# A change to a kernel

A Trainium2 kernel in raw Bass. Each change is traced through the code before it is run; then its result is given, and at the end why.

## The inputs

The reference program's inputs, by name, type and shape:

~~~text
L0_attn_X: float32 [8, 512, 256]
L0_attn_Wq: float32 [256, 1024]
L0_attn_Wk: float32 [256, 256]
L0_attn_Wv: float32 [256, 256]
L0_attn_Wpost: float32 [1024, 256]
L0_ffn_gate_w: float32 [64, 256]
L0_ffn_gate_bias: float32 [64]
L0_ffn_w_gate: float32 [64, 256, 128]
L0_ffn_w_up: float32 [64, 256, 128]
L0_ffn_w_down: float32 [64, 128, 256]
L1_attn_ln_g: float32 [256]
L1_attn_ln_b: float32 [256]
L1_attn_W_in: float32 [1024, 256]
L1_attn_W_x: float32 [96, 512]
L1_attn_W_dt: float32 [512, 64]
L1_attn_b_dt: float32 [512]
L1_attn_W_out: float32 [256, 512]
L1_attn_conv_w: float32 [512, 1, 4]
L1_attn_conv_b: float32 [512]
L1_attn_A_log: float32 [512, 16]
L1_attn_D_param: float32 [512]
L1_attn_alpha: float32 [1]
L1_ffn_W_in: float32 [2040, 256]
L1_ffn_b_in: float32 [2040]
L1_ffn_W_out: float32 [256, 2040]
~~~

## The kernel

This version passes the check below. Parts that the changes do not touch are left out, as marked.

~~~python
import concourse.bass as bass
from concourse import mybir
from contextlib import ExitStack
import numpy as np
NB, SEQ, DM = 8, 512, 256
P = 128
TILES = SEQ // P
NT = NB * TILES
KC = DM // P
HEADS, GROUPS, HD = 16, 4, 64
HPG = HEADS // GROUPS
EXPERTS, EG, TOPG, TOPK, CAP = 64, 8, 4, 8, 256
# ... lines 13 to 16 left out
ROW = DM + EXPERTS
LOW, HIGH = 16, CAP // 16
PER_GROUP = P // HIGH
BLOCKS = EXPERTS * CAP // P
DI, DS, DTR, DCONV = 512, 16, 64, 4
CB = DI // P
TREES, DEPTH = 8, 7
# ... lines 24 to 31 stand in the diff
RING_S_ATT, RING_P, RING_STAT = 3, 4, 4
LAG_EXP, LAG_T, LAG_AV, LAG_RAN = 1, 2, 4, 5
PAIRS, PAIR_STEPS = HEADS // 2, 2 * TILES
RING_X, RING_E, RING_H = 6, 5, 4
# ... lines 36 to 50 stand in the diff
    def wait_ge(self, sem, value):
        if value > self.seen.get(sem.name, 0):
            self.engine.wait_ge(sem, value)
            self.seen[sem.name] = value
class Parts:
# ... lines 56 to 58 left out
    def first(self, b): pass
    def first_end(self): pass
    def ssm_weights(self): pass
# ... lines 62 to 98 left out
    def ssm_xs(self, b, cb): pass
    def ssm_xd(self, b): pass
    def ssm_half(self, b): pass
    def ssm_bc(self, b): pass
# ... lines 103 to 111 stand in the diff
    def ssm_sig(self, b, cb): pass
    def ssm_gate(self, b, cb): pass
    def ssm_pre(self, b): pass
    def ssm_out(self, b, pair): pass
    def ssm_fin(self, b, i): pass
# ... lines 117 to 119 left out
def in_order(E):
    def attention(b):
# ... lines 122 to 150 left out
    def trees(b):
# ... lines 152 to 154 left out
        for r in range(TREES + 2):
            if 0 <= r - READY_AT < 2 and b + 2 < NB:
                E.att_ready(b + 2, r - READY_AT)
            E.tree_a(b, r)
            yield 3.0 if r < TREES else 0.4
            E.tree_b(b, r)
            yield 3.0 if r >= 2 else 0.4
        E.tree_o(b)
# ... lines 163 to 169 stand in the diff
                E.att_ready(b, half)
        for b in range(NB + 2):
            if b < NB:
                yield from attention(b)
                done["attention"] = b + 1
            if b >= 1 and b - 1 < NB:
                while done["normed"] < b:
# ... lines 177 to 185 left out
    def fill(units):
        owed[0] += units
        while owed[0] > 0:
            took = next(filler, None)
            if not took:
                owed[0] = 0.0
                return
            owed[0] -= took
# ... lines 194 to 196 left out
    def gathers():
        for b in range(1, NB):
# ... lines 199 to 201 left out
            for n in range(TILES * TOPK):
                E.cmb_step(b, n)
                done["gathered"] = b + (n == TILES * TOPK - 1)
                yield True
    gathering = gathers()
    def gather_until(count):
        while done["gathered"] < count:
# ... lines 209 to 215 stand in the diff
            yield 0
        done["gated"] = b + 1
        E.cmb_stats(b)
        yield 0
        E.cmb_rsqrt(b)
        yield 0
        for half in range(2):
            E.cmb_norm(b, half)
            yield 0
        done["normed"] = b + 1
        E.ssm_stats(b)
        yield 0
        E.ssm_rsqrt(b)
        yield 0
# ... lines 230 to 249 stand in the diff
            yield 0.5
            E.ssm_scale(b, c)
            yield 0
        for cb in range(CB):
# ... lines 254 to 266 left out
        yield 0
        E.ssm_xd(b)
        yield 1.7
# ... lines 270 to 277 stand in the diff
            yield 1.7
            E.ssm_sig(b, cb)
            yield 0
# ... lines 281 to 283 left out
        for pair in range(TILES // 2):
            E.ssm_out(b, pair)
            yield 3.4
            for i in (2 * pair, 2 * pair + 1):
                E.ssm_fin(b, i)
            yield 0
# ... lines 290 to 311 stand in the diff
            if k == LOAD_AT:
                E.cmb_load(b + 1)
            if k == HEAD_AT:
                fill_until("attention", b + 2)
                fill_until("begun", b + 1)
                gather_until(b + 2)
            if k >= HEAD_AT:
                next(ahead, 0)
        return work
    def run(g):
        for _ in g:
# ... lines 323 to 333 left out
    def first(b):
# ... lines 335 to 340 left out
        E.first(b)
        yield 1.5
    E.loads()
    for b in range(2):
        E.att_load(b)
# ... lines 346 to 352 stand in the diff
            E.first_end()
        if b % 2:
            together(routing(b // 2 - 1), (filler, ATTENTION_PER_ROUTING))
# ... lines 356 to 361 stand in the diff
    for n in range(TILES * TOPK):
        E.cmb_step(0, n)
        fill(FILL_PER_COMBINE)
    fill_until("attention", 1)
    for _ in inputs(0):
        fill(FILL_PER_HEAD)
        next(gathering)
# ... lines 369 to 379 stand in the diff
            fill(units / 2)
        run(sides)
    for g in range(NB * SCAN, NB * SCAN + LAG_SUM):
        E.ssm_step(g)
        E.ssm_mid(g)
    fill_until("trees", NB)
    run(tail(NB - 1))
    E.end()
def build_program(nc, X, Wq, Wk, Wv, Wpost, gateT, gate_bias, w_gate, w_up, w_down, ln_gb, WinT, WxT, WdtT,
# ... lines 389 to 393 left out
    def sem(name):
        return ctx.enter_context(nc.semaphore(name))
    def sems(name, n):
        return [sem(f"{name}{i}") for i in range(n)]
    def sb(name, shape, dt=fp32):
        return ctx.enter_context(nc.sbuf_tensor(name, shape, dt))
# ... lines 400 to 402 left out
    bc_dram = nc.dram_tensor("bc_dram", [NB, 2 * DS, SEQ], fp32, kind="Internal").ap()
# ... lines 404 to 409 left out
    chan_sb = sb("chan_sb", [P, CB, DCONV + 3])
    A_sb = sb("A_sb", [P, CB, DS])
# ... lines 412 to 417 left out
    WinT_sb = sb("WinT_sb", [P, KC, 2 * DI])
# ... lines 419 to 429 left out
    PT = sb("PT", [P, RING_P, TILES, P])
    AT = sb("AT", [P, HEADS // 2, SEQ])
    negmax = sb("negmax", [P, RING_STAT])
    rowsum, rowrec, rowinv = sb("rowsum", [P, 2, PAIR_STEPS]), sb("rowrec", [P, PAIR_STEPS]), sb("rowinv", [P, PAIR_STEPS, HD])
    inv_bc = sb("inv_bc", [P, SEQ])
    acc_sb = sb("acc_sb", [P, TILES, DM])
    x1 = sb("x1", [P, 2, TILES, DM])
# ... lines 437 to 443 stand in the diff
    arena = sb("arena", [P, ARENA])
    at = [0]
    def part_of_arena(name, *dims, base=None):
        n = int(np.prod(dims))
        if base is not None:
            at[0] = base
        v = arena[:, at[0]:at[0] + n]
        if len(dims) == 2:
            v = v.rearrange("p (a b) -> p a b", b=dims[1])
        elif len(dims) == 3:
            v = v.rearrange("p (a b c) -> p a b c", b=dims[1], c=dims[2])
        at[0] += n
# ... lines 456 to 465 stand in the diff
    xn_all = part_of_arena("xn_all", NT, DM, base=0)
    RT = [part_of_arena(f"route{i}", NT, EXPERTS) for i in range(5)]
    gw_sb = part_of_arena("gw", KC, EXPERTS)
    bias_sb, base_sb, glt_sb = part_of_arena("bias", EXPERTS), part_of_arena("base", EXPERTS), part_of_arena("glt", EG, EG)
    tab_const, tab_short = part_of_arena("tab_const", 2 * LOW + 3 + PER_GROUP), part_of_arena("tab_short", LOW).bitcast(bf16)
    tab_id, tab_pair, tab_own = tab_const[:, 2 * LOW:2 * LOW + 1], tab_const[:, 2 * LOW + 1:2 * LOW + 3], tab_const[:, 2 * LOW + 3:]
    tab_f, tab_idx = part_of_arena("tab_f", BLOCKS // LOW, 2, LOW), part_of_arena("tab_idx", BLOCKS).bitcast(i32)
# ... lines 473 to 489 left out
    bank = [ctx.enter_context(nc.psum_tensor(f"bank{i}", [P, SEQ], fp32)) for i in range(8)]
    PROBT, AV, SIDE = 3, 4, 5
    PROJ = PROBT
    K_LEAD, Q_LEAD = 0, 1
    MA, MB = 6, 7
    DECAY = (MA, MB)
# ... lines 496 to 499 left out
    def whole(v):
        return v.rearrange("p a b -> p (a b)")
    x_in = sems("x_in", NB)
    w_first, w_small, w_att, w_ssm = sem("w_first"), sem("w_small"), sem("w_att"), sem("w_ssm")
    pool_const, dve_tri, dve_path, a_exp, a_ok = (sem(n) for n in ("pool_const", "dve_tri", "dve_path", "a_exp", "a_ok"))
    W_FIRST, W_SMALL, W_ATT, W_SSM = 16 * 5, 16 * 8, 16 * 7, 16 * 4
    dve_stats, pool_rsqrt = sem("dve_stats"), sem("pool_rsqrt")
# ... lines 507 to 512 left out
    first_norm, first_tr, first_xT, first_logits, first_scores = (sem("first_" + n) for n in ("norm", "tr", "xT", "logits", "scores"))
    x_att = sems("x_att", 2)
    (att_norm, att_tr, att_xT, att_vmm, att_v, att_kmm, att_qmm, att_k, att_q, att_scored, att_max, att_exp, att_inv,
     att_invmm, att_invbc, att_turned, att_pt, att_av, att_at, att_postmm, att_s) = (sem("att_" + n) for n in (
         "norm", "tr", "xT", "vmm", "v", "kmm", "qmm", "k", "q", "scored", "max", "exp", "inv",
         "invmm", "invbc", "turned", "pt", "av", "at", "postmm", "s"))
    routed, route_sel, route_pos, route_copied, route_weight, route_rank, route_idx = (sem(n) for n in (
        "routed", "route_sel", "route_pos", "route_copied", "route_weight", "route_rank", "route_idx"))
    rows_out, weights_out = sem("rows_out"), sem("weights_out")
    tab_ready, tab_high, tab_low, tab_ids, tab_mm, tab_step, tab_done = (sem("tab_" + n) for n in (
        "ready", "high", "low", "ids", "mm", "step", "done"))
    xe_zero, wg_step, wg_out, wy_in = sem("xe_zero"), sem("wg_step"), sem("wg_out"), sems("wy_in", 2)
    xe_in, we_in, y_out = sems("xe_in", RING_X), sems("we_in", RING_E), sems("y_out", 2)
    exp_turn, exp_xT, exp_wide, exp_gated, exp_silu, exp_hidden, exp_narrow, exp_y = (sem("exp_" + n) for n in (
        "turn", "xT", "wide", "gated", "silu", "hidden", "narrow", "y"))
    x_cmb, gathered, stored = sems("x_cmb", 2), sems("gathered", TILES), sems("stored", 2)
    cmb_zero, cmb_silu, cmb_gate, cmb_x1, x1_norm = (sem(n) for n in ("cmb_zero", "cmb_silu", "cmb_gate", "cmb_x1", "x1_norm"))
# ... lines 530 to 536 stand in the diff
             "norm", "tr", "h", "in", "conv", "xs", "xdmm", "xd", "dtmm", "abs", "max", "soft", "dt", "u",
             "base", "decay", "input", "scan", "c_pool", "c_dve", "resmm", "res", "gate", "outmm", "fin"))
    att_rec = sem("att_rec")
    ssm_pre = sem("ssm_pre")
    ssm_tanh, ssm_tap, ssm_sum = sem("ssm_tanh"), sem("ssm_tap"), sems("ssm_sum", 2)
    def attended(b):
        return min(b + 2, NB)
    def c_by_pool(g):
        return g % 2 == 0 and g // SCAN < NB - 2
    def c_pool_before(g):
        return sum(c_by_pool(i) for i in range(g))
# ... lines 548 to 559 stand in the diff
    @block.sync
    def _(sp):
        w = Gate(sp)
        def load_x(b):
            sp.dma_start(xn_all[:, b * TILES:(b + 1) * TILES, :], X[b].rearrange("(t p) d -> p t d", p=P)).then_inc(x_in[b], 16)
        class Sync(Parts):
            def loads(self):
                load_x(0)
                sp.dma_start(gw_sb, gateT.rearrange("(c p) e -> p c e", p=P)).then_inc(w_first, 16)
                sp.dma_start(bias_sb, broadcast(gate_bias, EXPERTS)).then_inc(w_first, 16)
                sp.dma_start(base_sb, broadcast(slot_base, EXPERTS)).then_inc(w_first, 16)
                sp.dma_start(glt_sb.rearrange("p a b -> p (a b)"), broadcast(glt, EG * EG)).then_inc(w_first, 16)
                sp.dma_start(tab_const, table_const).then_inc(w_first, 16)
                for dst, src in ((stage[:, 0:P], tri), (stage[0:INNER, P:3 * P], path), (need_sb[:, :], need), (ffn_b_sb[:, :], ffn_b),
                                 (ln_gb_sb[:, :, :], ln_gb), (chan_sb[:, :, :], chan), (A_sb[:, :, :], A_log), (alpha_sb[:, :], broadcast(alpha, 1))):
                    sp.dma_start(dst, src).then_inc(w_small, 16)
                for b in range(1, NB):
                    load_x(b)
            def first(self, b):
                w.wait_ge(first_norm, b + 1)
                sp.dma_start(rows[b * SEQ:(b + 1) * SEQ, 0:DM].rearrange("(t p) d -> p t d", p=P), xn_all[:, b * TILES:(b + 1) * TILES, :]).then_inc(rows_out, 16)
            def route(self, part, j):
# ... lines 582 to 584 left out
                w.wait_ge(route_weight, part + 1)
                sp.dma_start(rows[t0 * P:t1 * P, DM:ROW].rearrange("(t p) e -> p t e", p=P), scores[:, t0:t1, :]).then_inc(weights_out, 16)
            def att_load(self, b):
                if b >= 2:
                    w.wait_ge(cmb_x1, 2 * (b - 1))
                sp.dma_start(s_sb[:, b % 2], X[b].rearrange("(t p) d -> p t d", p=P)).then_inc(x_att[b % 2], 16)
            def fetch(self, n):
# ... lines 592 to 594 left out
                w.wait_ge(tab_mm, NT)
                w.wait_ge(exp_narrow, n - RING_E + 1)
                for j, src in enumerate((w_gate[n], w_up[n])):
                    sp.dma_start(we[:, r, j, :].rearrange("p (c i) -> p c i", c=KC), src.rearrange("(c p) i -> p c i", p=P)).then_inc(we_in[r], 16)
                sp.dma_start(we[:, r, 2, :], w_down[n]).then_inc(we_in[r], 16)
# ... lines 600 to 602 left out
            def exp_step(self, n):
# ... lines 604 to 606 left out
                if n % PER_GROUP == 0 and 0 <= g < EXPERTS // PER_GROUP:
                    w.wait_ge(wg_step, (PER_GROUP + 1) * (g + 1))
                    sp.dma_start(wg_dram[g].rearrange("(p l) -> p l", l=LOW), wg[:, g % 2, :]).then_inc(wg_out, 16)
                    w.wait_ge(wg_out, 16 * (g + 1))
                    w.wait_ge(exp_y, PER_GROUP * (g - 1))
                    sp.dma_start(wy[:, g % 2, :, :].rearrange("p a b -> p (a b)"), wg_dram[g].rearrange("(a p) -> p a", p=P), allow_slow_non_contiguous=True).then_inc(wy_in[g % 2], 16)
            def cmb_load(self, b):
                w.wait_ge(stored[b % 2], 16 * (b // 2))
                w.wait_ge(route_idx, PARTS)
                sp.dma_start(x1[:, b % 2, :, :], X[b].rearrange("(t p) d -> p t d", p=P)).then_inc(x_cmb[b % 2], 16)
            def tree_w(self, b, kind, r):
# ... lines 618 to 624 left out
                for half, m in enumerate((INNER, P)):
                    k, lo = 2 * (r % 2) + half, r * NODES + half * INNER
                    if kind == "in":
                        sp.dma_start(tree_in[k][:, :, 0:m], ffn_WinT[:, lo:lo + m].rearrange("(c p) n -> p c n", p=P)).then_inc(tree_in_w[r % 2], 16)
                    else:
                        sp.dma_start(tree_out[k][0:m, :], ffn_WoutT[lo:lo + m, :]).then_inc(tree_out_w[r % 2], 16)
# ... lines 631 to 637 left out
            def tree_b(self, b, r):
                if 2 <= r < TREES:
                    self.tree_w(b, "out", r)
# ... lines 641 to 663 stand in the diff
            def end(self):
                for i in range(2):
                    w.wait_ge(stored[i], 16 * NB // 2)
                w.wait_ge(bc_out, 16 * NB)
                w.wait_ge(rows_out, 16 * NB)
                w.wait_ge(weights_out, 16 * PARTS)
# ... lines 670 to 672 left out
    def _(act):
# ... lines 674 to 678 left out
        class Scalar(Parts):
            def loads(self):
                for c in range(KC):
                    for half in range(2):
                        dst = Wk_sb[:, c, :].rearrange("p (g t d) -> p g t d", t=2, d=HD)[:, :, half, :]
                        act.dma_start(dst, Wk[c * P:(c + 1) * P, :].rearrange("p (g d) -> p g d", d=HD)).then_inc(w_att, 16)
                for dst, src in ((Wq_sb, Wq), (Wv_sb, Wv), (Wpost_sb, Wpost)):
                    act.dma_start(dst[:, :, :], src.rearrange("(c p) n -> p c n", p=P)).then_inc(w_att, 16)
            def first_turn(self, b, c):
                w.wait_ge(first_tr, 2 * b + c + 1)
                w.wait_ge(first_logits, b - 1)
                act.copy(xT_first[b % 2][:, c, :], bank[SIDE][:, :]).then_inc(first_xT, 1)
            def first(self, b):
# ... lines 692 to 697 stand in the diff
            def table(self, t):
                t -= LAG_IDS
                if not 0 <= t < NT:
# ... lines 701 to 705 left out
                act.activation(ids[0], hot, ACT.Identity, scale=tab_id).then_inc(tab_ids, 1)
                act.activation(ids[1], hot, ACT.Copy, scale=float(t)).then_inc(tab_ids, 1)
            def a_const(self):
                w.wait_ge(w_small, W_SMALL)
                act.activation(A_sb[:, :, :], A_sb[:, :, :], ACT.Exp).then_inc(a_exp, 1)
            def att_ready(self, b, half):
                xa, first = s_sb[:, b % 2], slice(b * TILES, (b + 1) * TILES)
                w.wait_ge(pool_rsqrt, 2 * (stats_first(b) + 1))
                w.wait_ge(x_att[b % 2], 16 * (b // 2 + 1))
                normalise(half, xa, xa, stats0[:, first, 1], stats0[:, first, 2]).then_inc(att_norm, 1)
# ... lines 716 to 757 left out
            def att_step(self, b, n):
# ... lines 759 to 768 left out
                p, at = n // PAIR_STEPS, n % PAIR_STEPS
# ... lines 770 to 787 left out
            def exp_step(self, n):
                n -= LAG_WIDEN
                if 0 <= n < EXPERTS:
                    w.wait_ge(exp_wide, n + 1)
                    w.wait_ge(exp_hidden, n - 1)
                    w.wait_ge(weights_out, 16 * PARTS)
                    act.activation(sg[:, n % 2, :], bank[MB][:, 0:CAP], ACT.Tanh, scale=0.5).then_inc(exp_gated, 1)
                n -= LAG_NARROW - LAG_WIDEN
                if 0 <= n < EXPERTS:
                    w.wait_ge(exp_narrow, n + 1)
                    w.wait_ge(y_out[n % 2], 16 * (n // 2))
                    g, own = n // PER_GROUP, n % PER_GROUP
# ... lines 800 to 805 left out
            def cmb_silu(self, b):
                for i in range(TILES):
                    w.wait_ge(gathered[i], 16 * TOPK * (b + 1))
                act.activation(whole(acc_sb), whole(acc_sb), ACT.Silu).then_inc(cmb_silu, 1)
# ... lines 810 to 815 left out
            def tree_a(self, b, r):
                if r >= TREES:
                    return
                for half, m in enumerate((INNER, P)):
# ... lines 820 to 822 left out
                    act.activation(act_sb[0:m, k, :], bank[half][0:m, :], ACT.Silu,
                                   bias=ffn_b_sb[0:m, 2 * r + half:2 * r + half + 1]).then_inc(tree_act, 1)
            def tree_o(self, b):
                w.wait_ge(tree_proj, 2 * TREES * (b + 1))
                for c in range(KC):
                    act.copy(oT[:, c, :], bank[3 + c][:, :]).then_inc(tree_oT, 1)
# ... lines 829 to 836 stand in the diff
                act.activation(hT[:, b % 2, c, :], bank[SIDE][:, :], ACT.Identity, scale=ln_gb_sb[:, 0, c:c + 1],
                               bias=ln_gb_sb[:, 1, c:c + 1]).then_inc(ssm_h, 1)
            def ssm_tap(self, b, cb):
                w.wait_ge(ssm_in, CB * b + cb + 1)
                act.activation(xy[:, b % 2, cb, :], bank[SIDE][:, :], ACT.Identity, scale=chan_sb[:, cb, DCONV - 1:DCONV],
                               bias=chan_sb[:, cb, DCONV:DCONV + 1]).then_inc(ssm_tap, 1)
            def ssm_tanh(self, b, cb):
                w.wait_ge(ssm_conv, (DCONV - 1) * (CB * b + cb + 1))
                w.wait_ge(ssm_xs, CB * b + cb - 1)
                w.wait_ge(ssm_fin, 3 * TILES * (b - 1))
                act.activation(res_sb[:, cb % 2, :], xy[:, b % 2, cb, :], ACT.Tanh, scale=0.5).then_inc(ssm_tanh, 1)
            def ssm_half(self, b):
                w.wait_ge(ssm_xdmm, b + 1)
                w.wait_ge(ssm_dtmm, CB * b)
                w.wait_ge(bc_out, 16 * b)
# ... lines 852 to 869 stand in the diff
                    elif g >= 2:
# ... lines 871 to 881 stand in the diff
                w.wait_ge(ssm_resmm, CB * b + cb + 1)
                w.wait_ge(ssm_gate, 2 * (CB * b + cb - 1))
                w.wait_ge(ssm_fin, 3 * TILES * b)
                w.wait_ge(ssm_xs, CB * min(b + 2, NB))
                act.activation(res_sb[:, cb % 2, :], bank[SIDE][:, :], ACT.Tanh, scale=0.5).then_inc(ssm_res, 1)
# ... lines 887 to 891 left out
    def _(dve):
        w = Gate(dve)
        steps = [0]
        def statistics(call, src, mean_of, inv_of):
# ... lines 896 to 905 left out
            dve.tensor_scalar(rst[:, :], bag[:, :, 1], EPS, None, ALU.add).then_inc(dve_stats, 1)
            dve.tensor_scalar(mean_of, bag[:, :, 0], -1.0, None, ALU.mult).then_inc(dve_stats, 1)
        def normalise(dst, src, mean_of, inv_of):
            for i in range(TILES):
                ins = dve.tensor_scalar(dst[:, i, :], src[:, i, :], mean_of[:, i:i + 1], inv_of[:, i:i + 1], ALU.add, ALU.mult)
# ... lines 911 to 918 stand in the diff
            return [at[:, i * T * EXPERTS:(i + 1) * T * EXPERTS].rearrange("p (a b) -> p a b", b=EXPERTS) for i in range(2)]
        def R2_of(part):
            return RT[3][:, part * T:(part + 1) * T, :]
        def first_stats(b):
            return stats0[:, b * TILES:(b + 1) * TILES, 0], stats0[:, b * TILES:(b + 1) * TILES, 1]
        class Vector(Parts):
# ... lines 925 to 940 left out
            def a_const(self):
                w.wait_ge(a_exp, 1)
                dve.tensor_scalar(A_sb[:, :, :], A_sb[:, :, :], -1.0, None, ALU.mult).then_inc(a_ok, 1)
                dve.tensor_scalar(alpha_sb[:, :], alpha_sb[:, :], SILU_HALF * SILU_HALF, None, ALU.mult).then_inc(alpha_ok, 1)
            def att_step(self, b, n):
# ... lines 946 to 949 left out
                p, at = n // PAIR_STEPS - 1, n % PAIR_STEPS
                if p < 0:
                    return
                use = PAIRS * b + p
                if at == 1:
                    w.wait_ge(att_exp, PAIR_STEPS * (use + 1))
                    w.wait_ge(att_inv, use)
                    dve.reciprocal(rowrec[:, :], rowsum[:, p % 2, :]).then_inc(att_rec, 1)
                if at == LAG_AV:
                    w.wait_ge(att_av, TILES * (use + 1))
                    w.wait_ge(att_invbc, use + 1)
# ... lines 961 to 963 left out
                    dve.tensor_tensor(AT[:, p, :], bank[AV][:, :], inv_bc[:, :], ALU.mult).then_inc(att_at, 1)
# ... lines 965 to 1132 left out
            def weigh(self, n):
                g, l, r = n // PER_GROUP, 2 * (n % PER_GROUP), n % RING_X
                own = wide(tab_own, [[0, 2], [1, PER_GROUP]])
# ... lines 1136 to 1163 left out
            def cmb_gate(self, b, half):
                own = slice(TILES // 2 * half, TILES // 2 * (half + 1))
# ... lines 1166 to 1168 left out
                dve.tensor_tensor(acc, acc, whole(s_sb[:, b % 2, own]), ALU.mult).then_inc(cmb_gate, 1)
                w.wait_ge(cmb_gate, 2 * b + half + 1)
                w.wait_ge(x_cmb[b % 2], 16 * (b // 2 + 1))
                dve.tensor_tensor(x, x, acc, ALU.add).then_inc(cmb_x1, 1)
# ... lines 1173 to 1178 left out
            def tree_b(self, b, r):
                if r < TREES:
# ... lines 1181 to 1183 left out
                    dve.tensor_scalar(dec_sb[0:INNER, r % 2, :], bank[0][0:INNER, :], ffn_b_sb[0:INNER, 2 * r:2 * r + 1], 0.0,
                                      ALU.add, ALU.is_gt).then_inc(tree_dec, 1)
                if 1 <= r <= TREES:
                    self.mask(b, r - 1, 0)
            def mask(self, b, r, half):
# ... lines 1189 to 1194 left out
                dve.scalar_tensor_tensor(masked[k][0:m, :], bank[2][0:m, :], need_sb[0:m, half:half + 1], act_sb[0:m, k, :],
                                         ALU.is_ge, ALU.mult).then_inc(tree_mask, 1)
# ... lines 1197 to 1199 left out
            def tap(self, b, cb, j):
                y = xy[:, b % 2, cb, j:]
                at = (DCONV - 1) * (CB * b + cb)
                w.wait_ge(ssm_tap, CB * b + cb + 1)
                w.wait_ge(ssm_conv, at + j - 1)
                dve.scalar_tensor_tensor(y, bank[SIDE][:, 0:SEQ - j], chan_sb[:, cb, DCONV - 1 - j:DCONV - j], y, ALU.mult, ALU.add).then_inc(ssm_conv, 1)
# ... lines 1206 to 1208 left out
                self.tap(b, cb, 3)
            def ssm_xs(self, b, cb):
                x = xy[:, b % 2, cb, :]
                w.wait_ge(ssm_tanh, CB * b + cb + 1)
# ... lines 1213 to 1230 stand in the diff
                    v, decay = st_sb[:, m % RING_S, :], bank[DECAY[m % 2]][:, :]
                    w.wait_ge(ssm_decay, m + 1)
                    w.wait_ge(ssm_input, m + 1)
                    dve.tensor_tensor_scan(v if c_by_pool(m) else decay, decay, v, 0.0, ALU.mult, ALU.add).then_inc(ssm_scan, 1)
# ... lines 1235 to 1250 stand in the diff
                at = 3 * (TILES * b + i)
                w.wait_ge(ssm_pre, 2 * b + i // 2 + 1)
                w.wait_ge(ssm_outmm, TILES * b + i // 2 * 2 + 2)
                w.wait_ge(alpha_ok, 1)
# ... lines 1255 to 1261 stand in the diff
    @block.gpsimd
    def _(pool):
        w = Gate(pool)
        def rsqrt(call, mean_of, inv_of, off_of):
# ... lines 1266 to 1270 left out
            pool.tensor_tensor(off_of, mean_of, inv_of, ALU.mult).then_inc(pool_rsqrt, 1)
        class Pool(Parts):
# ... lines 1273 to 1281 left out
            def exp_step(self, n):
# ... lines 1283 to 1286 left out
                w.wait_ge(weights_out, 16 * PARTS)
# ... lines 1288 to 1293 left out
                for i in range(2):
                    pool.indirect_dma_start(xe[:, r, i, :], None, rows, bass.IndirectOffsetOnAxis(ap=tab_idx[:, 2 * n + i:2 * n + i + 1], axis=0),
                                            bounds_check=NT * P - 1, oob_is_err=False).then_inc(xe_in[r], 16)
            def cmb_step(self, b, n):
# ... lines 1298 to 1301 left out
                w.wait_ge(gathered[i], 16 * (b * TOPK + k))
                pool.indirect_dma_start(acc_sb[:, i, :], None, ybuf, bass.IndirectOffsetOnAxis(ap=slot_idx[:, b * TILES + i, k:k + 1], axis=0),
                                        bounds_check=SLOTS - 1, oob_is_err=False, compute_op=ALU.add).then_inc(gathered[i], 16)
            def cmb_rsqrt(self, b):
                rsqrt(stats_x1(b), *(lnm[:, b % 2, i, :] for i in (0, 1, 4)))
            def ssm_rsqrt(self, b):
# ... lines 1308 to 1335 stand in the diff
        w = Gate(pe)
        def turn(src, banks, done):
            w.wait_ge(pool_const, 2)
            for c in range(KC):
                for i in range(TILES):
                    ins = pe.transpose(bank[banks[c]][:, i * P:(i + 1) * P], src[:, i, c * P:(c + 1) * P], ident[:, :])
                ins.then_inc(done, 1)
        class Tensor(Parts):
# ... lines 1344 to 1351 left out
            def first(self, b):
# ... lines 1353 to 1398 left out
            def score(self, b, n):
                for m in (n, n + 1):
# ... lines 1401 to 1410 left out
                    own = slice(j * HD, (j + 1) * HD)
                    pe.matmul(bank[m % RING_S_ATT][:, :], Qp[own, p % 2, i * P:(i + 1) * P], Kp[own, p // 2 % 2, :], start=True, stop=True).then_inc(att_scored, 1)
            def turn_p(self, b, m):
                p, at = (m + LAG_T) // PAIR_STEPS, (m + LAG_T) % PAIR_STEPS
# ... lines 1415 to 1423 left out
            def values(self, b, m, chunks):
                p, i, _ = att_place(m)
# ... lines 1426 to 1444 left out
            def att_step(self, b, n):
                p, at = n // PAIR_STEPS, n % PAIR_STEPS
# ... lines 1447 to 1500 left out
            def exp_step(self, n):
# ... lines 1502 to 1511 left out
                if 0 <= n < EXPERTS:
                    r = n % RING_E
                    g, own = n // PER_GROUP, n % PER_GROUP
# ... lines 1515 to 1615 left out
            def ssm_dt(self, b, cb):
                w.wait_ge(ssm_xd, b + 1)
                if cb:
                    w.wait_ge(ssm_max, CB * b + cb)
                pe.matmul(bank[SIDE][:, :], WdtT_sb[:, cb * P:(cb + 1) * P], xd[0:DTR, :], start=True, stop=True).then_inc(ssm_dtmm, 1)
# ... lines 1621 to 1659 left out
    before = np.tril(np.ones((EG, EG), f), -1)
# ... lines 1661 to 1687 left out
~~~

## The check

Each version is built for the chip and then run in the instruction-level simulator with its race detector on. The run must end, and the outputs must be finite and agree with the reference within bounds. A version can fail by a data race, a semaphore race, a deadlock, NaN or inf, wrong values, a read of memory that it has not written, or a refusal by the build. The simulator fills memory that was never written with NaN and refuses most reads of bytes that still belong to an earlier tile. The race detector takes semaphore waits and drains, with what follows from them, as order. Queue order serves between TensorE's matmuls and transposes, except in the row-tile case below; on another engine it does not order a compute instruction's write after an earlier compute instruction's read, whatever the distance. It also counts as data races, when nothing orders them, two engines on one PSUM bank and 32-partition quadrant, reads included; two matmuls from different row tiles of one tiling mode into one bank and quadrant; and two Pool instructions in which different Q7 cores both read or both write the same 16 partitions, the cores being counted from each operand's start partition. A wait on an engine's compute instruction covers its earlier compute instructions. Most reads of SBUF or PSUM bytes last written under another tensor's name are refused, padding included.

## Change 1, to the kernel above

~~~diff
--- before.py
+++ after.py
@@ -24,8 +24,10 @@
 NODES = 2 ** (DEPTH + 1) - 1
 INNER = 2 ** DEPTH - 1
 PAIR_CB = 2
-HALF_SCAN = PAIR_CB * DS
-SCAN = CB // PAIR_CB * HALF_SCAN
+SCAN = CB * DS
+DT_SLOTS = 7
+SIZE_PARTS = ((0, 2), (2, 1), (3, 1))
+PART_OF = (0, 0, 1, 2)
 EPS = 1e-5
 ROUTE_TILES = SEQ // EXPERTS
 PARTS = NT // ROUTE_TILES
@@ -36,15 +38,15 @@
 LAG_IDS, LAG_SLOTS = 1, 2
 LAG_WIDEN = PER_GROUP + 1
 LAG_NARROW = LAG_WIDEN + 1
-RING_S, RING_BC, BC_AHEAD = 10, 4, 3
+RING_S, RING_BC = 10, 2
 LAG_SCAN, LAG_C, LAG_SUM = 1, 2, 3
-ARENA = 20992
+ARENA = 22016
 ATTENTION_PER_ROUTING, ATTENTION_PER_TABLE = 1.0, 1.0
 FILL_PER_FIRST, FILL_PER_EXPERTS, FILL_PER_COMBINE, FILL_PER_HEAD = 1.0, 0.2, 1.6, 1.2
 FILL_PER_STEP, FILL_PER_LAST = 3.65, 1.8
 BIG = 3.0e38
 GONE = 65536.0
-LOAD_AT, HEAD_AT, READY_AT = 22, 22, 4
+LOAD_AT, HEAD_AT, LAST_AT, READY_AT = 22, 22, 61, 4
 class Gate:
     def __init__(self, engine):
         self.engine, self.seen = engine, {}
@@ -103,9 +105,9 @@
     def ssm_dt(self, b, cb): pass
     def ssm_abs(self, b, cb): pass
     def ssm_max(self, b, cb): pass
-    def ssm_soft(self, b, half): pass
-    def ssm_u(self, b, half): pass
-    def ssm_d(self, b, half): pass
+    def ssm_soft(self, b, part): pass
+    def ssm_u(self, b, part): pass
+    def ssm_d(self, b, part): pass
     def ssm_step(self, g): pass
     def ssm_mid(self, g): pass
     def ssm_res(self, b, cb): pass
@@ -163,7 +165,7 @@
         yield 2.0
         E.tree_g(b)
         yield 2.0
-    done = {"attention": 0, "begun": 0, "trees": 0, "normed": 0, "gated": 0, "gathered": 0}
+    done = {"attention": 0, "begun": 0, "trees": 0, "normed": 0, "gated": 0, "gathered": 0, "sized": 0, "inputs": 0}
     def filling():
         for b in range(2):
             for half in range(2):
@@ -209,7 +211,7 @@
             next(gathering)
     def inputs(b):
         E.cmb_silu(b)
-        for _ in range(3):
+        for _ in range(2):
             yield 0
         for half in range(2):
             E.cmb_gate(b, half)
@@ -230,20 +232,26 @@
         for half in range(2):
             E.ssm_norm(b, half)
             yield 0
-    def step_sizes(b, half):
-        for cb in range(PAIR_CB * half, PAIR_CB * (half + 1)):
-            E.ssm_dt(b, cb)
-            yield 0.9
-            E.ssm_abs(b, cb)
-            E.ssm_max(b, cb)
-            yield 0
-    def state_inputs(b, half):
-        E.ssm_soft(b, half)
+    def step_size(b, cb):
+        E.ssm_dt(b, cb)
+        yield 0.9
+        E.ssm_abs(b, cb)
+        E.ssm_max(b, cb)
         yield 0
-        E.ssm_u(b, half)
-        yield 0
-        E.ssm_d(b, half)
-        yield 0
+        done["sized"] = CB * b + cb + 1
+    def state_inputs():
+        for b in range(NB):
+            for part, (first, count) in enumerate(SIZE_PARTS):
+                while done["sized"] < CB * b + first + count:
+                    yield False
+                E.ssm_soft(b, part)
+                yield True
+                E.ssm_u(b, part)
+                yield True
+                E.ssm_d(b, part)
+                done["inputs"] = b + (part == len(SIZE_PARTS) - 1)
+                yield True
+    preparing = state_inputs()
     def head(b):
         for c in range(KC):
             E.ssm_h(b, c)
@@ -270,8 +278,8 @@
         E.ssm_half(b)
         yield 0
         E.ssm_bc(b)
-        yield from step_sizes(b, 0)
-        yield from state_inputs(b, 0)
+        for cb in range(CB - 1):
+            yield from step_size(b, cb)
     def tail(b):
         for cb in range(CB):
             E.ssm_res(b, cb)
@@ -290,22 +298,23 @@
         yield 0
         E.ssm_store(b)
     def side(b):
-        yield from step_sizes(b, 1)
         if b >= 1:
             fill_until("trees", b)
             yield from tail(b - 1)
         if b + 1 < NB:
             while done["normed"] < b + 2:
                 yield 0
-            while side_waits[0]:
+            while at[0] < HEAD_AT + 12:
                 yield 0
             yield from head(b + 1)
-    side_waits = [False]
-    def beside(b, k, sides, second, ahead):
-        side_waits[0] = k < HEAD_AT + 12
+            while at[0] < LAST_AT:
+                yield 0
+            yield from step_size(b + 1, CB - 1)
+    at = [0]
+    def beside(b, k, sides, ahead):
+        at[0] = k
+        next(preparing, None)
         work = next(sides, 0)
-        if k >= 4:
-            next(second, 0)
         if b + 1 < NB:
             if k % 2 == 1 or k % 8 == 0:
                 next(gathering, None)
@@ -346,7 +355,6 @@
     E.first_stats(0)
     for b in range(2):
         run(first(b))
-    E.ssm_weights()
     for b in range(2, NB):
         together(first(b), (filler, FILL_PER_FIRST))
         if b == 2:
@@ -356,6 +364,7 @@
     together(routing(PARTS - 1), (filler, ATTENTION_PER_ROUTING))
     together(table(), (filler, ATTENTION_PER_TABLE))
     E.a_const()
+    E.ssm_weights()
     together(experts(), (filler, FILL_PER_EXPERTS))
     E.cmb_begin(0)
     E.cmb_load(0)
@@ -369,11 +378,17 @@
     for work in head(0):
         fill(FILL_PER_HEAD - work)
         next(gathering)
+    for work in step_size(0, CB - 1):
+        fill(FILL_PER_HEAD - work)
+        next(preparing)
+    while done["inputs"] < 1:
+        next(preparing)
+        fill(FILL_PER_HEAD)
     for b in range(NB):
-        sides, second, ahead = side(b), state_inputs(b, 1), inputs(b + 1)
+        sides, ahead = side(b), inputs(b + 1)
         for k in range(SCAN):
             E.ssm_step(b * SCAN + k)
-            work = beside(b, k, sides, second, ahead)
+            work = beside(b, k, sides, ahead)
             units = (FILL_PER_STEP if done["attention"] < NB else FILL_PER_LAST) - work
             fill(units / 2)
             E.ssm_mid(b * SCAN + k)
@@ -437,7 +452,7 @@
     xn1 = sb("xn1", [P, TILES, DM])
     bst, bag = sb("bst", [P, TILES, 6]), sb("bag", [P, TILES, 2])
     rst = sb("rst", [P, TILES])
-    g1 = sb("g1", [P, 2, TILES, DM])
+    g1 = sb("g1", [P, TILES, DM])
     lnm = sb("lnm", [P, 2, 6, TILES])
     tree_in = [v.rearrange("p (b c) -> p b c", c=P) for v in (V_sb[:, 0, :], V_sb[:, 1, :], xaT[:, 0, 0:DM], xaT[:, 0, DM:SEQ])]
     tree_out = [V_sb[:, 2, :], V_sb[:, 3, :], xaT[:, 1, 0:DM], xaT[:, 1, DM:SEQ]]
@@ -456,10 +471,10 @@
         assert at[0] <= ARENA, (name, at[0])
         return v
     hT = part_of_arena("hT", 2, KC * SEQ, base=0).rearrange("p a (c s) -> p a c s", c=KC)
-    dt_sb, u_sb = part_of_arena("dt", CB, SEQ), part_of_arena("u", CB, SEQ)
+    dt_sb, u_sb = part_of_arena("dt", DT_SLOTS, SEQ), part_of_arena("u", DT_SLOTS, SEQ)
     xy = part_of_arena("xy", 2, CB, SEQ)
     xd, res_sb = part_of_arena("xd", SEQ), part_of_arena("res", 2, SEQ)
-    BC = part_of_arena("BC", RING_BC, 2, SEQ)
+    B_sb, C_sb = part_of_arena("B", RING_BC, SEQ), part_of_arena("C", RING_BC, SEQ)
     st_sb = part_of_arena("st", RING_S, SEQ)
     z_sb = [xy[:, i, 0:2, :].rearrange("p a b -> p (a b)").rearrange("p (t d) -> p t d", d=DM) for i in range(2)]
     fin_sb = res_sb.rearrange("p a (b c) -> p (a b) c", c=DM)
@@ -530,7 +545,7 @@
     tree_in_w, tree_out_w = sems("tree_in_w", 2), sems("tree_out_w", 2)
     (tree_tr, tree_xT, tree_logit, tree_act, tree_dec, tree_path, tree_mask, tree_proj, tree_oT, tree_turn, tree_g1) = (sem("tree_" + n) for n in (
         "tr", "xT", "logit", "act", "dec", "path", "mask", "proj", "oT", "turn", "g1"))
-    bc_in, bc_out, alpha_ok = sems("bc_in", RING_BC), sem("bc_out"), sem("alpha_ok")
+    b_in, c_in, bc_out, alpha_ok = sems("b_in", RING_BC), sems("c_in", RING_BC), sem("bc_out"), sem("alpha_ok")
     (ssm_norm, ssm_tr, ssm_h, ssm_in, ssm_conv, ssm_xs, ssm_xdmm, ssm_xd, ssm_dtmm, ssm_abs, ssm_max, ssm_soft, ssm_dt, ssm_u,
      ssm_base, ssm_decay, ssm_input, ssm_scan, ssm_c_pool, ssm_c_dve, ssm_resmm, ssm_res, ssm_gate, ssm_outmm, ssm_fin) = (
          sem("ssm_" + n) for n in (
@@ -548,12 +563,23 @@
     def c_dve_before(g):
         return g - c_pool_before(g)
     def ssm_place(g):
-        b, k = g // SCAN, g % SCAN
-        half, n, cb = k // HALF_SCAN, k % HALF_SCAN // PAIR_CB, k // HALF_SCAN * PAIR_CB + k % PAIR_CB
-        return b, half, cb, n, g // PAIR_CB
+        return g // SCAN, g % CB, g % SCAN // CB, g // CB
+    def size_slot(b, cb):
+        return (CB * b + cb) % DT_SLOTS
+    def size_runs(b, part):
+        first, count = SIZE_PARTS[part]
+        slot = size_slot(b, first)
+        cut = min(count, DT_SLOTS - slot)
+        runs = [(slice(slot, slot + cut), slice(first, first + cut))]
+        if cut < count:
+            runs.append((slice(0, count - cut), slice(first + cut, first + count)))
+        return runs
+    def scanned(b, cb):
+        use = CB * b + cb - DT_SLOTS
+        return SCAN * (use // CB + 1) - CB + use % CB + 1 if use >= 0 else 0
     def summed(g):
-        b, half, _, n, _ = ssm_place(g)
-        return ssm_sum[half], 16 * (DS * b + n + 1)
+        b, cb, n, _ = ssm_place(g)
+        return ssm_sum[cb // PAIR_CB], 16 * (DS * b + n + 1)
     def att_place(n):
         return n // PAIR_STEPS, n % PAIR_STEPS // 2, n % 2
     block = ctx.enter_context(nc.Block())
@@ -641,23 +667,29 @@
             def ssm_bc(self, b):
                 w.wait_ge(ssm_xd, b + 1)
                 sp.dma_start(bc_dram[b], xd[DTR:DTR + 2 * DS, :]).then_inc(bc_out, 16)
-            def bc_load(self, load):
-                b, n, r = load // (SCAN // PAIR_CB), load % DS, load % RING_BC
-                free = PAIR_CB * (load - RING_BC + 1)
+            def bc_load(self, load, dst, row, landed):
+                b, n = load // DS, load % DS
                 w.wait_ge(bc_out, 16 * (b + 1))
-                if free > 0:
-                    w.wait_ge(ssm_input, free)
-                    w.wait_ge(ssm_c_pool, c_pool_before(free))
-                    w.wait_ge(ssm_c_dve, c_dve_before(free))
-                src = bass.AP(bc_dram.tensor, bc_dram[b, n].offset, [[0, P], [DS * SEQ, 2], [1, SEQ]])
-                sp.dma_start(BC[:, r, :, :], src).then_inc(bc_in[r], 16)
+                src = bass.AP(bc_dram.tensor, bc_dram[b, row + n].offset, [[0, P], [1, SEQ]])
+                sp.dma_start(dst[:, load % RING_BC, :], src).then_inc(landed[load % RING_BC], 16)
+            def b_load(self, load):
+                w.wait_ge(ssm_input, CB * (load - RING_BC + 1))
+                self.bc_load(load, B_sb, 0, b_in)
+            def c_load(self, load):
+                if load >= RING_BC:
+                    w.wait_ge(ssm_c_pool, c_pool_before(CB * (load - RING_BC + 1)))
+                    w.wait_ge(ssm_c_dve, c_dve_before(CB * (load - RING_BC + 1)))
+                self.bc_load(load, C_sb, DS, c_in)
             def ssm_step(self, g):
                 if g == 0:
-                    for load in range(BC_AHEAD // PAIR_CB + 1):
-                        self.bc_load(load)
-                ahead = g + BC_AHEAD
-                if ahead % PAIR_CB == 0 and ahead < NB * SCAN:
-                    self.bc_load(ahead // PAIR_CB)
+                    self.b_load(0)
+                    self.c_load(0)
+                load = g // CB + RING_BC - 1
+                if load < NB * DS:
+                    if g % CB == 0:
+                        self.b_load(load)
+                    if g % CB == PAIR_CB:
+                        self.c_load(load)
             def ssm_store(self, b):
                 w.wait_ge(ssm_fin, 3 * TILES * (b + 1))
                 sp.dma_start(out[b].rearrange("(t p) d -> p t d", p=P), x1[:, b % 2, :, :]).then_inc(stored[b % 2], 16)
@@ -692,6 +724,7 @@
                 w.wait_ge(first_logits, b + 1)
                 act.activation(whole(scores[:, b * TILES:(b + 1) * TILES, :]), bank[SIDE][:, 0:TILES * EXPERTS], ACT.Sigmoid).then_inc(first_scores, 1)
             def ssm_weights(self):
+                w.wait_ge(route_idx, PARTS)
                 for dst, src in ((WinT_sb, WinT), (WxT_sb, WxT), (WoutT_sb, WoutT)):
                     act.dma_start(dst[:, :, :], src.rearrange("(c p) n -> p c n", p=P)).then_inc(w_ssm, 16)
                 act.dma_start(WdtT_sb[:, :], WdtT).then_inc(w_ssm, 16)
@@ -829,8 +862,8 @@
             def tree_g(self, b):
                 for j in range(2):
                     w.wait_ge(tree_turn, 2 * b + j + 1)
-                    w.wait_ge(stored[b % 2], 16 * (b // 2))
-                    act.activation(g1[:, b % 2, 2 * j:2 * j + 2, :].rearrange("p a b -> p (a b)"), bank[j][:, :], ACT.Silu).then_inc(tree_g1, 1)
+                    w.wait_ge(ssm_fin, 3 * TILES * b)
+                    act.activation(g1[:, 2 * j:2 * j + 2, :].rearrange("p a b -> p (a b)"), bank[j][:, :], ACT.Silu).then_inc(tree_g1, 1)
             def ssm_scale(self, b, c):
                 w.wait_ge(ssm_tr, 2 * b + c + 1)
                 w.wait_ge(ssm_resmm, CB * (b - 1))
@@ -852,18 +885,22 @@
                 act.activation(xd[0:DTR + 2 * DS, :], bank[SIDE][0:DTR + 2 * DS, :], ACT.Copy, scale=SILU_HALF).then_inc(ssm_xd, 1)
             def ssm_abs(self, b, cb):
                 w.wait_ge(ssm_dtmm, CB * b + cb + 1)
-                w.wait_ge(ssm_input, SCAN * (b - 1) + HALF_SCAN * (cb // PAIR_CB + 1))
-                act.activation(u_sb[:, cb, :], bank[SIDE][:, :], ACT.Abs, bias=chan_sb[:, cb, DCONV + 1:DCONV + 2]).then_inc(ssm_abs, 1)
-            def ssm_soft(self, b, half):
-                u = whole(u_sb[:, PAIR_CB * half:PAIR_CB * (half + 1), :])
-                w.wait_ge(ssm_abs, CB * b + PAIR_CB * (half + 1))
-                act.activation(u, u, ACT.Exp, scale=-1.0).then_inc(ssm_soft, 1)
-                w.wait_ge(ssm_soft, 2 * (2 * b + half) + 1)
-                act.activation(u, u, ACT.Ln, bias=1.0).then_inc(ssm_soft, 1)
+                w.wait_ge(ssm_input, scanned(b, cb))
+                act.activation(u_sb[:, size_slot(b, cb), :], bank[SIDE][:, :], ACT.Abs, bias=chan_sb[:, cb, DCONV + 1:DCONV + 2]).then_inc(ssm_abs, 1)
+            def ssm_soft(self, b, part):
+                places = [whole(u_sb[:, own, :]) for own, _ in size_runs(b, part)]
+                w.wait_ge(ssm_abs, CB * b + sum(SIZE_PARTS[part]))
+                for u in places:
+                    ins = act.activation(u, u, ACT.Exp, scale=-1.0)
+                ins.then_inc(ssm_soft, 1)
+                w.wait_ge(ssm_soft, 2 * (len(SIZE_PARTS) * b + part) + 1)
+                for u in places:
+                    ins = act.activation(u, u, ACT.Ln, bias=1.0)
+                ins.then_inc(ssm_soft, 1)
             def ssm_step(self, g):
                 if g < NB * SCAN:
-                    b, half, cb, n, _ = ssm_place(g)
-                    w.wait_ge(ssm_dt, 2 * b + half + 1)
+                    b, cb, n, _ = ssm_place(g)
+                    w.wait_ge(ssm_dt, len(SIZE_PARTS) * b + PART_OF[cb] + 1)
                     w.wait_ge(a_ok, 1)
                     if g >= 2 and c_by_pool(g - 2):
                         w.wait_ge(ssm_scan, g - 1)
@@ -871,11 +908,12 @@
                         w.wait_ge(ssm_c_dve, c_dve_before(g - 1))
                     w.wait_ge(exp_xT, EXPERTS)
                     w.wait_ge(exp_hidden, EXPERTS)
-                    act.activation(bank[DECAY[g % 2]][:, :], dt_sb[:, cb, :], ACT.Exp, scale=A_sb[:, cb, n:n + 1]).then_inc(ssm_decay, 1)
-            def ssm_d(self, b, half):
-                w.wait_ge(ssm_u, 2 * b + half + 1)
+                    act.activation(bank[DECAY[g % 2]][:, :], dt_sb[:, size_slot(b, cb), :], ACT.Exp, scale=A_sb[:, cb, n:n + 1]).then_inc(ssm_decay, 1)
+            def ssm_d(self, b, part):
+                first, count = SIZE_PARTS[part]
+                w.wait_ge(ssm_u, len(SIZE_PARTS) * b + part + 1)
                 w.wait_ge(ssm_xdmm, b + 1)
-                for cb in range(PAIR_CB * half, PAIR_CB * (half + 1)):
+                for cb in range(first, first + count):
                     y = xy[:, b % 2, cb, :]
                     act.activation(y, y, ACT.Copy, scale=chan_sb[:, cb, DCONV + 2:DCONV + 3]).then_inc(ssm_base, 1)
             def ssm_sig(self, b, cb):
@@ -911,8 +949,8 @@
             return ins
         ROWS = ROUTE_TILES * EG
         T = ROUTE_TILES
-        small = g1.rearrange("p a b c -> p (a b c)")
-        assert NT * EG * 6 + (PARTS + 1) * EXPERTS <= 2 * TILES * DM
+        small = whole(WinT_sb)
+        assert NT * EG * 6 + (PARTS + 1) * EXPERTS <= KC * 2 * DI
         carry_at = NT * EG * 6
         def ranks(part):
             at = R2_of(part).rearrange("p a b -> p (a b)").bitcast(bf16)
@@ -1213,18 +1251,23 @@
                 dve.scalar_tensor_tensor(x, res_sb[:, cb % 2, :], 1.0, x, ALU.add, ALU.mult).then_inc(ssm_xs, 1)
             def ssm_max(self, b, cb):
                 w.wait_ge(ssm_abs, CB * b + cb + 1)
-                w.wait_ge(ssm_decay, SCAN * (b - 1) + HALF_SCAN * (cb // PAIR_CB + 1))
-                dve.tensor_scalar(dt_sb[:, cb, :], bank[SIDE][:, :], chan_sb[:, cb, DCONV + 1:DCONV + 2], 0.0,
+                w.wait_ge(ssm_decay, scanned(b, cb))
+                dve.tensor_scalar(dt_sb[:, size_slot(b, cb), :], bank[SIDE][:, :], chan_sb[:, cb, DCONV + 1:DCONV + 2], 0.0,
                                   ALU.add, ALU.max).then_inc(ssm_max, 1)
-            def ssm_u(self, b, half):
-                own = slice(PAIR_CB * half, PAIR_CB * (half + 1))
-                dt, u = whole(dt_sb[:, own, :]), whole(u_sb[:, own, :])
-                w.wait_ge(ssm_max, CB * b + PAIR_CB * (half + 1))
-                w.wait_ge(ssm_soft, 2 * (2 * b + half) + 2)
-                dve.tensor_tensor(dt, dt, u, ALU.add).then_inc(ssm_dt, 1)
-                w.wait_ge(ssm_dt, 2 * b + half + 1)
+            def ssm_u(self, b, part):
+                runs, use = size_runs(b, part), len(SIZE_PARTS) * b + part
+                w.wait_ge(ssm_max, CB * b + sum(SIZE_PARTS[part]))
+                w.wait_ge(ssm_soft, 2 * use + 2)
+                for own, _ in runs:
+                    dt, u = whole(dt_sb[:, own, :]), whole(u_sb[:, own, :])
+                    ins = dve.tensor_tensor(dt, dt, u, ALU.add)
+                ins.then_inc(ssm_dt, 1)
+                w.wait_ge(ssm_dt, use + 1)
                 w.wait_ge(ssm_xs, CB * (b + 1))
-                dve.tensor_tensor(u, dt, whole(xy[:, b % 2, own, :]), ALU.mult).then_inc(ssm_u, 1)
+                for own, blocks in runs:
+                    dt, u = whole(dt_sb[:, own, :]), whole(u_sb[:, own, :])
+                    ins = dve.tensor_tensor(u, dt, whole(xy[:, b % 2, blocks, :]), ALU.mult)
+                ins.then_inc(ssm_u, 1)
             def ssm_step(self, g):
                 m = g - LAG_SCAN
                 if 0 <= m < NB * SCAN:
@@ -1235,16 +1278,16 @@
             def ssm_mid(self, g):
                 m = g - LAG_SCAN
                 if 0 <= m < NB * SCAN and not c_by_pool(m):
-                    load = ssm_place(m)[4]
+                    load = ssm_place(m)[3]
                     w.wait_ge(ssm_scan, m + 1)
-                    w.wait_ge(bc_in[load % RING_BC], 16 * (load // RING_BC + 1))
-                    dve.tensor_tensor(st_sb[:, m % RING_S, :], bank[DECAY[m % 2]][:, :], BC[:, load % RING_BC, 1, :], ALU.mult).then_inc(ssm_c_dve, 1)
+                    w.wait_ge(c_in[load % RING_BC], 16 * (load // RING_BC + 1))
+                    dve.tensor_tensor(st_sb[:, m % RING_S, :], bank[DECAY[m % 2]][:, :], C_sb[:, load % RING_BC, :], ALU.mult).then_inc(ssm_c_dve, 1)
             def ssm_gate(self, b, cb):
                 at, y, res = 2 * (CB * b + cb), xy[:, b % 2, cb, :], res_sb[:, cb % 2, :]
                 w.wait_ge(ssm_res, CB * b + cb + 1)
                 dve.scalar_tensor_tensor(bank[SIDE][:, :], res, 1.0, bank[SIDE][:, :], ALU.add, ALU.mult).then_inc(ssm_gate, 1)
                 w.wait_ge(ssm_gate, at + 1)
-                w.wait_ge(*summed(SCAN * b + HALF_SCAN * (cb // PAIR_CB + 1) - 1))
+                w.wait_ge(*summed(SCAN * (b + 1) - CB + cb))
                 dve.tensor_tensor(y, bank[SIDE][:, :], y, ALU.mult).then_inc(ssm_gate, 1)
             def ssm_fin(self, b, i):
                 fin, sl = fin_sb[:, i, :], b % 2
@@ -1255,7 +1298,7 @@
                 dve.scalar_tensor_tensor(fin, bank[SIDE][:, i % 2 * DM:(i % 2 + 1) * DM], alpha_sb[:, 0:1], fin, ALU.mult, ALU.add).then_inc(ssm_fin, 1)
                 w.wait_ge(ssm_fin, at + 1)
                 w.wait_ge(tree_g1, 2 * (b + 1))
-                dve.tensor_tensor(fin, fin, g1[:, sl, i, :], ALU.mult).then_inc(ssm_fin, 1)
+                dve.tensor_tensor(fin, fin, g1[:, i, :], ALU.mult).then_inc(ssm_fin, 1)
                 w.wait_ge(ssm_fin, at + 2)
                 dve.tensor_tensor(x1[:, sl, i, :], x1[:, sl, i, :], fin, ALU.add).then_inc(ssm_fin, 1)
         in_order(Vector())
@@ -1308,28 +1351,29 @@
                 rsqrt(stats_ssm(b), *(lnm[:, b % 2, i, :] for i in (2, 3, 5)))
             def ssm_step(self, g):
                 if g < NB * SCAN:
-                    b, half, cb, _, load = ssm_place(g)
-                    w.wait_ge(ssm_u, 2 * b + half + 1)
-                    w.wait_ge(bc_in[load % RING_BC], 16 * (load // RING_BC + 1))
+                    b, cb, _, load = ssm_place(g)
+                    w.wait_ge(ssm_u, len(SIZE_PARTS) * b + PART_OF[cb] + 1)
+                    w.wait_ge(b_in[load % RING_BC], 16 * (load // RING_BC + 1))
                     if g >= RING_S:
                         w.wait_ge(*summed(g - RING_S))
-                    pool.tensor_tensor(st_sb[:, g % RING_S, :], u_sb[:, cb, :], BC[:, load % RING_BC, 0, :], ALU.mult).then_inc(ssm_input, 1)
+                    pool.tensor_tensor(st_sb[:, g % RING_S, :], u_sb[:, size_slot(b, cb), :], B_sb[:, load % RING_BC, :], ALU.mult).then_inc(ssm_input, 1)
                 m = g - LAG_C
                 if 0 <= m < NB * SCAN and c_by_pool(m):
-                    v, load = st_sb[:, m % RING_S, :], ssm_place(m)[4]
+                    v, load = st_sb[:, m % RING_S, :], ssm_place(m)[3]
                     w.wait_ge(ssm_scan, m + 1)
-                    pool.tensor_tensor(v, v, BC[:, load % RING_BC, 1, :], ALU.mult).then_inc(ssm_c_pool, 1)
+                    w.wait_ge(c_in[load % RING_BC], 16 * (load // RING_BC + 1))
+                    pool.tensor_tensor(v, v, C_sb[:, load % RING_BC, :], ALU.mult).then_inc(ssm_c_pool, 1)
                 m = g - LAG_SUM
                 if 0 <= m < NB * SCAN and m % PAIR_CB == PAIR_CB - 1:
-                    b, half, _, n, _ = ssm_place(m)
+                    b, cb, n, _ = ssm_place(m)
                     first = (m - PAIR_CB + 1) % RING_S
                     w.wait_ge(ssm_c_pool, c_pool_before(m + 1))
                     w.wait_ge(ssm_c_dve, c_dve_before(m + 1))
-                    w.wait_ge(ssm_base, CB * b + PAIR_CB * (half + 1))
+                    w.wait_ge(ssm_base, CB * b + cb + 1)
                     if n:
-                        w.wait_ge(*summed(m - PAIR_CB))
-                    pool.dma_start(whole(xy[:, b % 2, PAIR_CB * half:PAIR_CB * (half + 1), :]), whole(st_sb[:, first:first + PAIR_CB, :]),
-                                   accum_op=ALU.add).then_inc(ssm_sum[half], 16)
+                        w.wait_ge(*summed(m - CB))
+                    pool.dma_start(whole(xy[:, b % 2, cb - PAIR_CB + 1:cb + 1, :]), whole(st_sb[:, first:first + PAIR_CB, :]),
+                                   accum_op=ALU.add).then_inc(ssm_sum[cb // PAIR_CB], 16)
         in_order(Pool())
     @block.tensor
     def _(pe):
~~~

### Trace

1. Hunks in order.
 - Constants: SCAN = 4·16 = 64 with cb innermost; seven dt/u slots; three size parts; ring 2 each for B and C; ARENA 22016; LAST_AT 61.
 - Stubs take `part`; `done` gains sized and inputs; `inputs` yields twice after silu.
 - `step_size` and one `preparing` generator replace the half-wise pair; `head` sizes cb 0..2; `side` sizes cb 3 at k ≥ 61; `beside` loses `second`.
 - `ssm_weights` moves after `a_const`; a prologue prepares batch 0.
 - g1 loses its parity; the arena is relaid; bc_in becomes b_in/c_in.
 - New index helpers; SP loads split.
 - ACT: weights wait, tree_g wait, abs, soft, step, d. `small` moves to WinT_sb. DVE: max, u, mid, gate, fin. Pool: input, c, accumulating DMA.

2. Space. hT 2048 + dt 3584 + u 3584 + xy 4096 + xd 512 + res 1024 + B 1024 + C 1024 + st 5120 = 22016 words, exactly ARENA. The arena grows 4096 bytes per partition and g1 shrinks from 8192 to 4096, so the total is unchanged.

3. Scratch in WinT_sb. It needs 32·8·6 + 5·64 = 1856 words of 2048. Could the weight DMA land on live scratch? `w.wait_ge(route_idx, PARTS)` holds ACT until all four routing parts report; `ssm_weights` also comes later in program order. The routing body is left out; the printed wait closes what can be seen.

4. Single g1. `tree_g(b)` waits `ssm_fin` 12·b, so every fin multiply of batch b-1 has read g1 first. Could ACT reach it before issuing the tail(b-1) work? Trees(b) follow attention(b+1) in the filler and need about 45 units, while tail(b-1) takes the first steps of scan b. Paced that way, tree_g follows the tail; attention's unit count is left out.

5. Size slots. Batch 0 uses 0–3, batch 1 uses 4,5,6,0, batch 5 uses 6,0,1,2. `scanned(1,3)`: use 0, giving 64 - 4 + 0 + 1 = 61, so slot 0 is reused after inputs and decays of g = 60, the last cb 0 step. `size_runs(5,0)` gives slot 6 with block 0 and slot 0 with block 1. Soft counts run 2·(3b+part)+1 and +2; increments sit on the last run, and that wait covers the earlier run.

6. Is a size part issued before its step needs it? At k = 61 `ssm_dt(b+1,3)` is issued; k = 62 issues abs and max; k = 63 sets sized after `preparing` has been polled. In the next scan soft comes at k = 1 and u at 2, before step 3 needs part 2; d comes at 3. This requires head to end by about k = 60; its middle yields are left out. The printed ones leave room for about three per cb, so no cycle is established.

7. B and C rings. `b_load(load)` waits ssm_input 4(load-1), so the slot's previous row, load-2, is consumed. `c_load` waits both C counts to the same place. Each consumer waits its full 16·(load//2+1), so one DMA is in flight per semaphore. At g = 60 load 16 needs bc_out 32; with head near the pace above, `ssm_bc(1)` comes earlier. Pool's C read now has its own c_in wait.

8. `ssm_d` and base. Part 0 gives ssm_base 4b+2, parts 1 and 2 reach 4b+4; the DMA at cb = 1 asks 4b+2 and at cb = 3 asks 4b+4. ACT's in-place scale waits `ssm_u`, so DVE's read of xy is finished. This closes.

9. Accumulating DMA. `ssm_sum[cb // PAIR_CB]` rises 16 per n, and the guard on the previous one is `if n: w.wait_ge(*summed(m - CB))`. What orders n = 0 of batch 1 after n = 15 of batch 0 on the same semaphore? Formerly the halves were scanned 32 steps each, so the same half's previous DMA lay 32 steps back and `summed(g - RING_S)` had covered it. Now it lies four steps back.
 - Pair 0: n = 15 is m = 61, issued at step 64; n = 0 is m = 65, issued at step 68. Ring waits up to g = 68 reach summed(58), which is n = 14.
 - Pair 1: n = 15 is m = 63, issued at step 66; n = 0 is m = 67, issued at step 70. Ring waits up to g = 70 reach summed(60), which is pair 0 on ssm_sum[0]. The wait that names pair 1's n = 15, summed(62), first stands at g = 72.

10. Could another path order them? For pair 0 the tail may help: `ssm_gate(0,0)` waits ssm_sum[0] ≥ 256, and if issued in `beside` at k = 2 it precedes DVE's mid for m = 65, whose `ssm_c_dve` Pool awaits at step 68. For pair 1, the gate that waits ssm_sum[1] is cb = 2, after two whole cb rounds of the tail with at least two yields each. With the gate at the third resume it falls at k = 8; even with only the two printed yields per round it falls at k = 6. The DMA at step 70 needs DVE only through m = 67, whose mid is g = 68, so the gate is later. Up to step 70, `ssm_base`, `ssm_scan`, `ssm_input`, B and C loads do not wait for ssm_sum[1] to reach 256. No semaphore path orders the pair.

11. Effect. Before step 66's DMA, ssm_sum[1] is at 240. Both DMAs can be in flight, each adding 16. The wait at g = 72, `summed(62)` = (ssm_sum[1], 256), can be met by either one's increments. The Trainium skill's DMA page says two DMAs in flight sharing a semaphore make an intermediate count say nothing about the first, and that the same queue does not order DMAs. Pool would then rewrite st slot 2 while the first DMA may still read it. The xy destinations differ by parity, so the ambiguous wait is the root.

12. Weighing. Space, slots, rings and base close on printed lines; tree_g and head pacing rest partly on left-out yields. The batch boundary on ssm_sum[1] has no closing line, and recurs at each of the seven boundaries. A data race on st follows from the same hole, but the ambiguous wait is the direct fault. The forecast is a semaphore race, unless a left-out line supplies order.

Verdict before the run: it fails with a semaphore race (chance of passing: 20 in 100).

### Result

The version failed with a semaphore race.

~~~text
SemaphoreRace: Pool (I-15464) waits for semaphore $253 ssm_sum1 >= 256, which can be met by Pool (I-15428) (incremented it to 256) and also by Pool (I-15456) (incremented it to 272): on hardware the wait may pass after either.
~~~

## Trying a fix

Steps 9 to 11 found this: Pool waits for `ssm_sum1 >= 256`, and I-15428 (to 256) and I-15456 (to 272) fit n = 15 of batch 0 and n = 0 of batch 1. `if n:` skips `summed(m - CB)`, which already names the missing predecessor.

~~~diff
--- before.py
+++ after.py
@@ -1371,5 +1371,5 @@
                     w.wait_ge(ssm_c_dve, c_dve_before(m + 1))
                     w.wait_ge(ssm_base, CB * b + cb + 1)
-                    if n:
+                    if m >= CB:
                         w.wait_ge(*summed(m - CB))
                     pool.dma_start(whole(xy[:, b % 2, cb - PAIR_CB + 1:cb + 1, :]), whole(st_sb[:, first:first + PAIR_CB, :]),
~~~

For m = 67, `summed(63)` is `ssm_sum[1]` at 256, so the next DMA follows the increments that every earlier wait counts, on Pool and in `ssm_gate`. Pair 0 gets the same at m = 65, and so do all seven boundaries. The awaited DMA is already issued, so the new wait closes no cycle. What remains is a fault the first one hid: `tree_g` ahead of `tail`, the head's pacing, or the scratch in `WinT_sb`, all partly on left-out lines. Chance of passing: 82 in 100.

The patched version passed the check.

The run confirms that waiting for `summed(m - CB)` removes the race, and that tree_g order, head pacing and the `WinT_sb` scratch hold in the checker; the patched version was not run on a chip. The patch cures the fault. It gives up overlap of a pair's DMAs across a batch boundary; for pair 0 it may repeat the gate's order. Separate `ssm_sum` semaphores by batch parity would be another place to mend.

## Why change 1 failed

An increment is safe when ordered after the wait, or after the increments that the wait counts; the new n = 0 DMA was neither. Before the change, the halves were scanned apart: the ring wait at step 72 covered m = 63, and the upper half's next n = 0 DMA, m = 97, left at step 100. On a chip, Pool's step-72 write to `st_sb` slot 2 could overtake the first DMA's read; not run there.

The trace in hindsight. Step 9 decided it, and steps 10 and 11 tied it to the ambiguous wait.

Three statements are false. Step 4's "need about 45 units": the printed yields of `trees` before `tree_g` alone sum to 49.6 + 2.0 = 51.6. Step 9's "lay 32 steps back": m = 63 to m = 97, or m = 31 to m = 65, is 34. Step 10's "needs DVE only through m = 67": earlier in step 70 Pool waits for `ssm_scan` 69 before its C multiply of m = 68, and DVE issues that scan at step 69, k = 5. The cb = 2 gate at k = 6 or 8 is still later, so the conclusion stands.

Steps 3, 4 and 6 lean on left-out lines, as does step 10's gate timing. The patched version's pass settles steps 3, 4 and 6 for the checker. Step 12's data race on `st_sb` shares the missing wait, and the patched version shows none.

To carry over. When a loop reorder brings DMAs on one semaphore closer together, recheck the first iteration of each outer trip: a guard such as `if n:` may have relied on distance, so compare issue steps with the first wait that names the previous DMA's count.
